# A change to a kernel

A Trainium2 kernel in raw Bass. Each change is traced through the code before it is run; then its result is given, and at the end why.

## The inputs

From the reference program:

~~~python
kernel_name = 'mk_hybrid_d2_jaxref_r8_12bae8'
~~~

The reference program's inputs, by name, type and shape:

~~~text
L0_attn_a_x: float32 [2, 512, 512]
L0_attn_a_w_q: float32 [512, 512]
L0_attn_a_w_k: float32 [512, 512]
L0_attn_a_w_v: float32 [512, 512]
L0_attn_a_w_o: float32 [512, 512]
L0_attn_b_W_in: float32 [2048, 512]
L0_attn_b_conv_w: float32 [1024, 4]
L0_attn_b_conv_b: float32 [1024]
L0_attn_b_W_x: float32 [64, 1024]
L0_attn_b_W_dt: float32 [1024, 32]
L0_attn_b_b_dt: float32 [1024]
L0_attn_b_A_log: float32 [1024, 16]
L0_attn_b_D: float32 [1024]
L0_attn_b_W_out: float32 [512, 1024]
L0_ffn_w_gate: float32 [1376, 512]
L0_ffn_b_gate: float32 [1376]
L0_ffn_w_up: float32 [1376, 512]
L0_ffn_b_up: float32 [1376]
L0_ffn_w_down: float32 [512, 1376]
L0_ffn_b_down: float32 [512]
L1_attn_a_wq: float32 [4096, 512]
L1_attn_a_wk: float32 [1024, 512]
L1_attn_a_wv: float32 [1024, 512]
L1_attn_a_wo: float32 [512, 4096]
L1_attn_b_w_gate: float32 [1376, 512]
L1_attn_b_w_up: float32 [1376, 512]
L1_attn_b_w_down: float32 [512, 1376]
L1_ffn_route_w: float32 [8, 512]
L1_ffn_A: float32 [8, 16, 512]
L1_ffn_Bw: float32 [8, 512, 16]
~~~

## The kernel

This version passes the check below. Parts that the changes do not touch are left out, as marked.

~~~python
from contextlib import ExitStack
import numpy as np
import concourse.bass as bass
from concourse import mybir
F32 = mybir.dt.float32
F32R = mybir.dt.float32r
I32 = mybir.dt.int32
BF16 = mybir.dt.bfloat16
ALU = mybir.AluOpType
ACT = mybir.ActivationFunctionType
AX = mybir.AxisListType
P = 128
B, L, H = 2, 512, 512
TT, HC = L // P, H // P
INTER = 1376
FK = -(-INTER // P)
D_IN, N_ST, R_DT, K_CONV = 1024, 16, 32, 4
DT = D_IN // P
A_HEADS, A_DK = 32, 16
G_KV, G_REP, G_HD = 8, 4, 128
GH = G_KV * G_REP
# ... lines 22 to 28 stand in the diff
TOPK = INTER // 2
TK_W = [512, 512, INTER - 1024]
LN_EPS, RMS_EPS = 1e-5, 1e-6
RING, RING_IN = 8, 4
HL = L // 2
QS = 8
NG = 4
SEG = HL + 1
G_RING = 3
def unit_names():
# ... lines 39 to 43 left out
    names += [(w, h) for h in range(G_KV * G_REP) for w in ("gq", "go")]
# ... lines 45 to 82 left out
def item_units(item):
    kind = item[0]
    if kind == "attn_qkv":
        return [("aq", m) for m in range(HC)] + [("ak", m) for m in range(HC)] + [("av", c) for c in range(HC)]
    if kind == "attn_out":
        return [("ao", c) for c in range(HC)]
    if kind == "fproj":
        return [("fg", item[2]), ("fu", item[2])]
    if kind == "fdown":
        return [("fd", item[2])]
    if kind == "mproj":
        return [("mx", i) for i in range(DT)]
    if kind == "mback":
        i = item[2]
        return ([("mg", i)] if i < DT else []) + ([("mo", i - 1)] if i else [])
    if kind == "gqa":
        out = [("gv", i) for i in range(2 * HC)] + [("gk", 0), ("gq", 0), ("gq", 1)]
        for h in range(GH):
            if h + 2 < GH:
                out.append(("gq", h + 2))
            if (h + 3) % G_REP == 0 and h + 3 < GH:
                out.append(("gk", (h + 3) // G_REP))
            if h % G_REP == 0 and h:
                out += [("go", h - G_REP + r) for r in range(G_REP)]
        return out + [("go", GH - G_REP + r) for r in range(G_REP)]
# ... lines 108 to 128 stand in the diff
        out[name] = (at, at + w)
        at += w
    return out, at
CONST, CONST_W = columns([("ident", P), ("mask", P), ("key_scale", P), ("cos", L), ("sin", L), ("rev", E)])
SMALL, SMALL_W = columns([("b_gate", FK), ("b_up", FK), ("conv_w", DT * K_CONV), ("conv_b", DT), ("b_dt", DT), ("D", DT),
                          ("A_log", DT * N_ST), ("W_x", DT * 64), ("W_dt", D_IN), ("route_A", HC * (E * R_LORA + E)), ("Bw", H)])
# ... lines 135 to 142 stand in the diff
g_v g_v_kept g_k g_q g_swap g_cos g_rot g_roped g_q_high g_k_split g_q_split g_scores g_shift g_exp g_p g_turned g_pT_act g_pT_dve
g_values g_hi g_lo g_out
l_h l_read l_wh l_turned l_kept l_out
k_bits k_cand k_count k_mask k_gate k_up k_silu k_up_kept k_abs k_masked k_turned k_hi k_lo k_acc
# ... lines 147 to 157 left out
def hybrid_layers(nc, x_d, units_d, const_d, small_d, bdown_d, out_d):
# ... lines 159 to 166 left out
    with ExitStack() as ctx:
# ... lines 168 to 171 left out
        stack_in = [s["a_stack_in_0"], s["a_stack_in_1"], s["a_stack_in_2"]]
        x_in = [s["x_in_0"], s["x_in_1"]]
        bc_in = [s["m_bc_in_0"], s["m_bc_in_1"]]
        max_in = [s["a_max_in_0"], s["a_max_in_1"]]
        stack_out = [s["a_stack_out_0"], s["a_stack_out_1"]]
# ... lines 177 to 185 left out
        x = sb("x_sb", [P, B, TT, H])
        hT_hi = sb("hT_hi", [P, B, HC, L], F32R)
        hT_lo = sb("hT_lo", [P, B, HC, L], F32R)
# ... lines 189 to 201 left out
        def cut(stage, words, parts=1, dt=F32):
            at = cuts.get(stage, 0)
            cuts[stage] = at + words
            base, size = areas["rows" if stage in ("n", "l", "m_rows") else "stages"]
            assert cuts[stage] <= size, (stage, cuts[stage])
# ... lines 207 to 223 stand in the diff
        m_bc = cut("m", 2 * N_ST * HL, 2 * N_ST)
        m_e, m_l, m_dt = cut("m_rows", 2 * HL, 2), cut("m_rows", 2 * HL, 2), cut("m_rows", 4 * HL, 4)
        m_v, m_dtx = cut("m", 2 * HL, 2), cut("m", 2 * HL, 2)
        m_dA, m_st = cut("m", 2 * NG * SEG, 2 * NG), cut("m", G_RING * NG * SEG, G_RING * NG)
# ... lines 228 to 237 left out
        g_k_hi, g_k_lo = f_hi, f_lo
        g_q_hi, g_q_lo = cut("g", 1024, 2, F32R), cut("g", 1024, 2, F32R)
        g_s0 = cut("g", P)
        g_pr = cut("g", TT * (TT + 1) // 2 * P)
# ... lines 242 to 248 stand in the diff
        k_s, k_u, k_abs = cut("k", TT * INTER, TT), cut("k", TT * INTER, TT), cut("k", TT * INTER, TT)
        k_eq = cut("k", INTER)
        k_junk = cut("k", INTER, 2, BF16)
        k_sign = k_eq[:, :].bitcast(BF16)
# ... lines 253 to 258 left out
        l_whT = cut("l", L)
        l_eq, l_rank, l_hot = cut("l", TT * E, TT), cut("l", TT * E, TT), cut("l", TT * E, TT)
        l_max, l_first = cut("l", TT), cut("l", TT)
        ps = ctx.enter_context(nc.psum_tensor("ps", [P, 8, 512], F32))
        def col(name, lo=0, hi=None):
            a, b = (CONST if name in CONST else SMALL)[name]
            t = const if name in CONST else small
            return t[:, a + lo:(a + hi if hi is not None else b)]
# ... lines 267 to 273 stand in the diff
            def did(ins, sem=None):
                sem = step if sem is None else sem
                ins.then_inc(sem, 1)
                made[sem.name] = made.get(sem.name, 0) + 1
                eng.wait_ge(sem, made[sem.name])
            def go(ins, sem=None):
                sem = step if sem is None else sem
                ins.then_inc(sem, 1)
                made[sem.name] = made.get(sem.name, 0) + 1
            def own(sem, back):
                if made.get(sem.name, 0) > back:
                    eng.wait_ge(sem, made[sem.name] - back)
            def need(sem, k=1):
                seen[sem.name] = seen.get(sem.name, 0) + k
                eng.wait_ge(sem, seen[sem.name])
            def reuse(name, sem, depth=1, step=1):
                uses[name] = uses.get(name, 0) + 1
                if uses[name] > depth:
                    eng.wait_ge(sem, step * (uses[name] - depth))
# ... lines 293 to 298 left out
            return dict(did=did, go=go, own=own, need=need, reuse=reuse, f_reuse=f_reuse, skip_f=skip_f)
        block = ctx.enter_context(nc.Block())
        @block.sync
        def _(sp):
            c = counting(sp)
            sp.dma_start(x[:, 0], x_d[0].rearrange("(t p) h -> p t h", p=P)).then_inc(x_in[0], 16)
            sp.dma_start(const[:, :], const_d).then_inc(s["const_in"], 16)
            at = {"u": 0, "bc": 0}
            def load_units(upto):
                while at["u"] < min(upto, len(order)):
                    u = at["u"]
                    if u >= RING_IN:
                        sp.wait_ge(s["unit_split"], u - RING_IN + 1)
                    sp.dma_start(w_in[:, u % RING_IN], units_d[UNIT_AT[order[u]]]).then_inc(unit_in[u % RING_IN], 16)
                    at["u"] += 1
            def load_bc(b, half, q):
                for r in (q * QS, q * QS + 4, N_ST + q * QS, N_ST + q * QS + 4):
                    sp.dma_start(m_bc[:, r:r + 4], bc_d[b, r:r + 4, half * HL:(half + 1) * HL].partition_broadcast(P))\
                        .then_inc(bc_in[q], 16)
            load_units(RING_IN)
            sp.dma_start(x[:, 1], x_d[1].rearrange("(t p) h -> p t h", p=P)).then_inc(x_in[1], 16)
            sp.dma_start(small[:, :], small_d).then_inc(s["small_in"], 16)
            sp.dma_start(bdown[:, :], bdown_d.partition_broadcast(P)).then_inc(s["bdown_in"], 16)
            for n, it in enumerate(items):
                nxt = first_unit[n] + len(item_units(it))
                b = it[1]
                if it[0] == "attn_qkv":
                    load_units(first_unit[n] + 2 * HC)
                    for qk in range(2):
                        for m in range(HC):
                            if qk:
# ... lines 330 to 358 stand in the diff
                    sp.wait_ge(s["m_bc_out"], 16 * (b + 1))
                    load_bc(b, 0, 0)
                    load_bc(b, 0, 1)
                elif it[0] == "scan" and it[2:] in ((0, DT - 1, 1), (1, 0, 0)):
                    load_units(first_unit[n] + RING_IN)
                    left = it[4] * QS // NG
                    sp.wait_ge(s["m_u"], (2 * b + 1) * DT * N_ST // NG - left)
                    sp.wait_ge(s["m_hc"], (2 * b + 1) * DT * N_ST // NG - left)
# ... lines 367 to 370 left out
            for b in range(B):
                sp.wait_ge(s["x_added"], row_done[b])
                sp.dma_start(out_d[b].rearrange("(t p) h -> p t h", p=P), x[:, b]).then_inc(s["x_out"], 16)
            sp.wait_ge(s["x_out"], 16 * B)
        @block.gpsimd
        def _(pool):
            c = counting(pool)
            need = c["need"]
            at, ropes = {"u": 0}, {"all": 0, "q": 0}
            pool.wait_ge(s["const_in"], 16)
            def split_units(upto):
                while at["u"] < min(upto, len(order)):
                    u = at["u"]
# ... lines 384 to 387 left out
                    c["did"](nc.gpsimd.tensor_scalar(w_hi[:, r], raw, 1.0, 1.0, ALU.mult, ALU.mult), s["unit_hi"])
                    c["did"](nc.gpsimd.tensor_tensor(w_lo[:, r], raw, w_hi[:, r].bitcast(F32), ALU.subtract), s["unit_split"])
                    at["u"] += 1
            for n, it in enumerate(items):
                if it[0] == "topk":
                    split_units(first_unit[n] + 2 * len(TK_W) * HC)
                    for t in range(TT):
                        need(s["k_mask"])
                        c["did"](nc.gpsimd.tensor_tensor(k_s[:, t], k_u[:, t], k_abs[:, t], ALU.mult), s["k_masked"])
                    split_units(first_unit[n] + len(item_units(it)))
                elif it[0] == "gqa":
                    names = item_units(it)
                    for k, name in enumerate(names):
                        if name[0] not in ("gk", "gq"):
                            continue
# ... lines 403 to 405 left out
                        c["did"](nc.gpsimd.tensor_tensor(sw, sw, col("sin"), ALU.mult), s["g_rot"])
                        ropes["all"] += 1
                        if name[0] == "gq":
                            need(s["g_q_high"])
                            r = ropes["q"] % 2
                            c["did"](nc.gpsimd.tensor_tensor(g_q_lo[:, r], g_qk[:, r], g_q_hi[:, r].bitcast(F32), ALU.subtract), s["g_q_split"])
# ... lines 412 to 414 left out
                    split_units(first_unit[n] + len(item_units(it)))
        @block.tensor
        def _(pe):
            c = counting(pe)
# ... lines 419 to 425 stand in the diff
                drains[sem.name] = drains.get(sem.name, 0) + 1
                drained[bank] = (sem, drains[sem.name])
                return ps[:, bank]
            def mm(out, lhsT, rhs, start, stop, sem=None):
                ins = T.matmul(out, lhsT, rhs, start=start, stop=stop)
                if sem is not None:
                    ins.then_inc(sem, 1)
                elif at["owed"]:
                    ins.then_inc(s["unit_used"], at["owed"])
                    at["owed"] = 0
            def mm3(out, lhi, llo, rhi, rlo, start, stop, sem=None):
                mm(out, llo, rhi, start, False)
                mm(out, lhi, rlo, False, False)
                mm(out, lhi, rhi, False, stop, sem)
            def turn(out, in_, sem=None):
                ins = T.transpose(out, in_, ident)
                if sem is not None:
                    ins.then_inc(sem, 1)
            def unit(name, ahead=0):
                u = at["u"] + ahead
# ... lines 446 to 448 left out
            def release(k=1):
                at["u"] += k
                at["owed"] += k
            def project(bank_ap, name, b, sem):
                hi, lo = unit(name)
                for k in range(HC):
                    w = slice(k * P, (k + 1) * P)
# ... lines 456 to 458 left out
            def rows(bank_ap, names, src_hi, src_lo, t, width, sem):
                for k in range(HC):
                    hi, lo = unit(names[k], k)
                    w = slice(t * P, (t + 1) * P)
                    mm3(bank_ap[:, 0:width], src_hi[:, k, w], src_lo[:, k, w], hi[:, 0:width], lo[:, 0:width],
                        k == 0, k == HC - 1, sem if k == HC - 1 else None)
            def turn_tiles(src, turned, drain):
                for k in range(HC):
                    o = claim(k, drain)
                    for t in range(TT):
                        turn(o[:, t * P:(t + 1) * P], src[:, t, k * P:(k + 1) * P], turned if t == TT - 1 else None)
# ... lines 470 to 473 left out
            def attn_qkv(b):
                for w in ("aq", "ak"):
                    for m in range(HC):
                        project(claim(4 + m % 2, s["a_lo"]), (w, m), b, s["a_proj"])
                for t in range(TT):
                    rows(claim(t, s["a_v_kept"]), [("av", k) for k in range(HC)], hT_hi[:, b], hT_lo[:, b], t, H, s["a_v"])
                release(HC)
# ... lines 481 to 528 stand in the diff
                need(s["o_lo"], HC)
                for t in range(TT):
                    rows(claim(4 + t % 2, s["x_added"]), [("ao", k) for k in range(HC)], a_oT_hi, a_oT_lo, t, H, s["a_out"])
                release(HC)
            def down(name, k, last, split, acc, kp=P):
                need(split)
                hi, lo = unit(name)
                for t in range(TT):
                    if k == 0:
                        claim(t, s["x_added"])
                    w = slice(t * P, (t + 1) * P)
# ... lines 540 to 542 left out
            def fproj(b, k):
                project(claim(4, s["f_gated"]), ("fg", k), b, s["f_gate"])
                project(claim(5, s["f_mul"]), ("fu", k), b, s["f_up"])
            def fdown(b, k):
                down(("fd", k), k, FK - 1, s["f_split"], s["f_acc"])
            def mproj(b):
                for i in range(DT):
                    project(claim(4 + i % 2, s["m_pad"]), ("mx", i), b, s["m_proj"])
            def mssm(b):
                need(s["m_silu"], DT)
                claim(6, s["m_ssm_kept"])
                for t in range(TT):
                    for i in range(DT):
                        mm(ps[:, 6, t * 64:(t + 1) * 64], m_xs[:, i, t * P:(t + 1) * P], col("W_x", i * 64, (i + 1) * 64),
                           i == 0, i == DT - 1, s["m_ssm"] if (t, i) == (TT - 1, DT - 1) else None)
            def mturn(b):
                need(s["m_rows"])
                o = claim(7, s["m_rows_kept"])
                for t in range(TT):
                    turn(o[0:64, t * P:(t + 1) * P], m_ssm[:, t], s["m_turned"] if t == TT - 1 else None)
            def scan_first(b):
                need(s["m_rows_kept"])
            def scan(b, half, i, q):
                def time_steps(i):
                    o = claim(6, s["m_dt_clip"])
                    for r in range(2):
                        mm(o[:, r * HL:(r + 1) * HL], col("W_dt", (i + r) * P, (i + r + 1) * P)[0:R_DT],
# ... lines 570 to 574 left out
                if q == 0:
                    if i % 2 and i + 1 < DT:
                        time_steps(i + 1)
                    claim(7, s["m_y_kept"])
                for g in range(q * QS // NG, (q + 1) * QS // NG):
                    need(s["m_hc"])
                    slot = scan_group(b, half, i, g) % G_RING * NG
                    for r in range(NG):
                        st = g * NG + r
                        mm(ps[:, 7, 0:HL], ident, m_st[:, slot + r, 1:SEG], st == 0, st == N_ST - 1, s["m_y"] if r == NG - 1 else None)
            def mback(b, i):
                if i < DT:
                    project(claim(4 + i % 2, s["f_gated"]), ("mg", i), b, s["f_gate"])
# ... lines 588 to 590 left out
            def gqa(b):
                for half in range(2):
                    for t in range(TT):
                        rows(claim(t, s["g_v_kept"]), [("gv", half * HC + k) for k in range(HC)], hT_hi[:, b], hT_lo[:, b], t, 512, s["g_v"])
                    release(HC)
                def claim_rope(bank):
                    o = claim(bank, s["g_swap"])
                    drains["g_swap"] += 1
                    drained[bank] = (s["g_swap"], drains["g_swap"])
# ... lines 600 to 604 left out
                def scores(h):
# ... lines 606 to 610 left out
                    for t in range(TT):
                        bank, at_s = g_bank[t]
# ... lines 613 to 666 left out
            def lora(b):
                for t in range(TT):
                    o = claim(4 + t // 2, s["l_read"]) if t % 2 == 0 else ps[:, 4 + t // 2]
                    a, w = t % 2 * EW, slice(t * P, (t + 1) * P)
# ... lines 671 to 674 left out
                o = claim(6, s["l_kept"])
                for t in range(TT):
                    turn(o[:, t * P:(t + 1) * P], l_wh[:, t], s["l_turned"] if t == TT - 1 else None)
                need(s["l_kept"])
                for t in range(TT):
                    mm(claim(t, s["x_added"]), l_whT[:, t * P:(t + 1) * P], col("Bw"), True, True, s["l_out"])
            def topk(b):
                for j, w in enumerate(TK_W):
                    for kind, sem, drain, bank in (("tg", s["k_gate"], s["k_silu"], 0), ("tu", s["k_up"], s["k_up_kept"], 4)):
                        for t in range(TT):
                            rows(claim(bank + t, drain), [(kind, j, k) for k in range(HC)], hT_hi[:, b], hT_lo[:, b], t, w, sem)
                        release(HC)
                need(s["k_masked"], TT)
                for k in range(FK + 1):
                    if k < FK:
                        kp = min(P, INTER - k * P)
                        o = claim(4 + k % 2, s["k_lo"])
                        for t in range(TT):
                            turn(o[0:kp, t * P:(t + 1) * P], k_s[:, t, k * P:k * P + kp], s["k_turned"] if t == TT - 1 else None)
# ... lines 694 to 705 left out
        def _(act):
            c = counting(act, s["act_step"])
            did, go, need, reuse = c["did"], c["go"], c["need"], c["reuse"]
            A = nc.scalar.activation
            heads_done = {"g": 0, "swap": 0, "counts": 0}
            def ln(b):
                need(s["ln_stat"])
                did(A(sd[:, :], mv[:, :, 1], ACT.Sqrt, bias=eps[:, 0:1]), s["ln_sqrt"])
                for k in range(HC):
                    need(s["ln_turned"])
                    did(A(hT_hi[:, b, k], ps[:, k], ACT.Copy), s["ln_hi"])
# ... lines 717 to 743 stand in the diff
                    did(A(a_oT_hi[:, k], ps[:, k], ACT.Copy), s["o_hi"])
            def fmul(b, k):
                need(s["f_gate"])
                reuse("f_g", s["f_mul"])
                did(A(f_g[:, :], ps[:, 4], ACT.Silu, bias=col("b_gate", k, k + 1)), s["f_gated"])
            def mproj(b):
                need(s["m_pad_zero"])
                for i in range(DT + 1):
                    if i < DT:
                        need(s["m_proj"])
                        reuse("m_pad", s["m_conv"], 2)
                        did(A(m_pad[:, i % 2, K_CONV - 1:K_CONV - 1 + L], ps[:, 4 + i % 2], ACT.Copy), s["m_pad"])
                    if i:
                        need(s["m_conv"])
                        did(A(m_xs[:, i - 1], m_acc[:, (i - 1) % 2], ACT.Silu), s["m_silu"])
            def mssm(b):
                need(s["m_rms_in"])
                did(A(m_rms, m_rms, ACT.Sqrt, bias=eps[:, 1:2]), s["m_rms_sqrt"])
            def mturn(b):
                need(s["m_turned"])
                did(A(m_ssmT[0:64, :], ps[0:64, 7], ACT.Copy), s["m_rows_kept"])
            def scan(b, half, i, q):
                def time_steps(i):
                    need(s["m_dt_pre"])
                    reuse("m_e", s["m_dt_sub"])
                    for r in range(2):
                        did(A(m_e[:, r], ps[:, 6, r * HL:(r + 1) * HL], ACT.Abs, bias=col("b_dt", i + r, i + r + 1)))
                    did(A(m_e, m_e, ACT.Exp, scale=-1.0), s["m_dt_exp"])
                    did(A(m_l, m_e, ACT.Ln, bias=1.0), s["m_dt_ln"])
# ... lines 773 to 776 left out
                for g in range(q * QS // NG, (q + 1) * QS // NG):
# ... lines 778 to 780 left out
                    for r in range(NG):
                        st = i * N_ST + g * NG + r
                        go(A(m_dA[:, n % 2 * NG + r, 1:SEG], m_dt[:, i % 4], ACT.Exp, scale=negA[:, st:st + 1]), s["m_dA"])
                if q == 0 and i % 2 and i + 1 < DT:
                    time_steps(i + 1)
            def mback(b, i):
                if i < DT:
                    need(s["f_gate"])
                    reuse("f_g", s["f_mul"])
                    did(A(f_g[:, :], ps[:, 4 + i % 2], ACT.Silu), s["f_gated"])
            def gqa(b):
                for half in range(2):
                    for t in range(TT):
                        need(s["g_v"])
                        did(A(g_v[:, t, half * 512:(half + 1) * 512], ps[:, t], ACT.Copy), s["g_v_kept"])
                def swap(bank):
                    need(s["g_cos"])
                    reuse("g_sw", s["g_roped"], 2)
                    sw = g_sw[:, heads_done["swap"] % 2]
                    heads_done["swap"] += 1
                    did(A(sw[0:64, :], ps[64:128, bank], ACT.Copy), s["g_swap"])
                    did(A(sw[64:128, :], ps[0:64, bank], ACT.Copy), s["g_swap"])
                def exp(t):
                    bank, at_s = g_bank[t]
# ... lines 805 to 808 left out
                    did(A(g_p[t], g_s0 if t == 0 else ps[:, bank, at_s:at_s + (t + 1) * P], ACT.Exp, bias=g_sh[:, t:t + 1],
                          scale=G_HD ** -0.5, accum_out=g_sum[:, t:t + 1]), s["g_exp"])
# ... lines 811 to 846 left out
            def topk(b):
                lo = 0
                for w in TK_W:
                    for t in range(TT):
                        need(s["k_gate"])
                        did(A(k_s[:, t, lo:lo + w], ps[:, t, 0:w], ACT.Silu), s["k_silu"])
                        did(A(k_abs[:, t, lo:lo + w], k_s[:, t, lo:lo + w], ACT.Abs), s["k_abs"])
                    lo += w
                first = heads_done["counts"]
                def one_bit(counts, cands):
                    act.wait_ge(s["k_cand"], cands + 1)
                    for r in range(2):
                        A(k_sign[:, r * INTER:(r + 1) * INTER], k_abs[:, 2 + r], ACT.Sign, bias=k_cand.bitcast(F32)[:, 2 + r:3 + r], scale=-1.0,
# ... lines 860 to 866 left out
                for k in range(FK):
# ... lines 868 to 870 left out
                    did(A(f_hi[0:kp, k % 2], ps[0:kp, 4 + k % 2], ACT.Copy), s["k_hi"])
# ... lines 872 to 874 left out
            for n, it in enumerate(items):
                if n == 1:
                    act.wait_ge(s["small_in"], 16)
                    did(A(negA[:, :], col("A_log"), ACT.Exp), s["negA_exp"])
# ... lines 879 to 884 left out
        def _(dve):
            c = counting(dve, s["dve_step"])
            did, go, need, reuse = c["did"], c["go"], c["need"], c["reuse"]
            V = nc.vector
            done = {"g": 0, "bits": 0, "cands": 0, "swap": 0}
            own, held = c["own"], []
            def split(hi, lo, src, sem):
                did(V.tensor_copy(hi, src))
                did(V.tensor_tensor(lo, src, hi.bitcast(F32), ALU.subtract), sem)
            def add_rows(b, t, bank):
                go(V.tensor_tensor(x[:, b, t], x[:, b, t], ps[:, bank], ALU.add), s["x_added"])
            def ln(b):
                own(s["x_added"], 0)
                for t in range(TT):
                    go(V.bn_stats(stat[:, t], x[:, b, t]))
                own(s["dve_step"], 0)
                for t in range(TT - 1):
                    go(V.bn_aggr(mv[:, t], stat[:, t]))
                did(V.bn_aggr(mv[:, TT - 1], stat[:, TT - 1]), s["ln_stat"])
                need(s["ln_sqrt"])
                did(V.reciprocal(sd[:, :], sd[:, :]))
                for t in range(TT):
                    go(V.tensor_scalar(xn[:, t], x[:, b, t], mv[:, t, 0:1], sd[:, t:t + 1], ALU.subtract, ALU.mult), s["ln_rows"])
                for k in range(HC):
                    need(s["ln_hi"])
                    go(V.tensor_tensor(hT_lo[:, b, k], ps[:, k], hT_hi[:, b, k].bitcast(F32), ALU.subtract), s["ln_lo"])
            def attn_qkv(b):
# ... lines 912 to 953 stand in the diff
                    did(V.tensor_tensor(a_oT_lo[:, k], ps[:, k], a_oT_hi[:, k].bitcast(F32), ALU.subtract), s["o_lo"])
                for t in range(TT):
                    need(s["a_out"])
                    add_rows(b, t, 4 + t % 2)
# ... lines 958 to 961 left out
            def fmul(b, k):
# ... lines 963 to 967 left out
                did(V.scalar_tensor_tensor(f_s[:, :], ps[:, 5], col("b_up", k, k + 1), f_g[:, :], ALU.add, ALU.mult), s["f_mul"])
# ... lines 969 to 973 left out
            def mproj(b):
                did(V.memset(m_pad[:, :, 0:K_CONV - 1], 0.0), s["m_pad_zero"])
                for i in range(DT):
# ... lines 977 to 981 left out
                    did(V.tensor_scalar(acc, m_pad[:, i % 2, 0:L], w[0], col("conv_b", i, i + 1), ALU.mult, ALU.add))
                    for j in range(1, K_CONV):
                        did(V.scalar_tensor_tensor(acc, m_pad[:, i % 2, j:j + L], w[j], acc, ALU.mult, ALU.add),
                            s["m_conv"] if j == K_CONV - 1 else None)
            def mssm(b):
                need(s["m_ssm"])
                did(V.tensor_copy(m_ssm, ps[:, 6, 0:TT * 64].rearrange("p (t f) -> p t f", t=TT)), s["m_ssm_kept"])
                did(V.tensor_tensor(m_sq, m_ssm, m_ssm, ALU.mult))
                parts = ((0, R_DT), (R_DT, R_DT + N_ST), (R_DT + N_ST, R_DT + 2 * N_ST))
                for k, (lo, hi) in enumerate(parts):
                    ms = m_rms[:, k * TT:(k + 1) * TT]
                    did(V.reduce_sum(ms, m_sq[:, :, lo:hi], AX.X))
                    did(V.tensor_scalar(ms, ms, 1.0 / (hi - lo), None, ALU.mult), s["m_rms_in"] if k == 2 else None)
                need(s["m_rms_sqrt"])
                did(V.reciprocal(m_rms, m_rms))
                for k, (lo, hi) in enumerate(parts):
                    did(V.tensor_tensor(m_ssm[:, :, lo:hi], m_ssm[:, :, lo:hi], across(m_rms[:, k * TT:(k + 1) * TT], hi - lo),
                                        ALU.mult), s["m_rows"] if k == 2 else None)
            def scan(b, half, i, q):
                tokens = slice(half * HL, (half + 1) * HL)
                def time_steps_1(i):
                    need(s["m_dt_exp"])
                    for r in range(2):
                        go(V.tensor_scalar(m_dt[:, i % 4 + r], ps[:, 6, r * HL:(r + 1) * HL], col("b_dt", i + r, i + r + 1), 0.0,
                                           ALU.add, ALU.max), s["m_dt_clip"] if r else None)
                    did(V.tensor_scalar(m_v, m_e, 1.0, 1.0, ALU.add, ALU.subtract))
                    did(V.tensor_tensor(m_v, m_v, m_e, ALU.subtract))
                def time_steps_2(i):
                    dt = m_dt[:, i % 4:i % 4 + 2]
                    need(s["m_dt_ln"])
                    did(V.tensor_tensor(m_v, m_l, m_v, ALU.subtract), s["m_dt_sub"])
                    did(V.tensor_tensor(dt, dt, m_v, ALU.add))
                    did(V.tensor_tensor(m_dtx, dt, m_xs[:, i:i + 2, tokens], ALU.mult), s["m_dtx"])
# ... lines 1015 to 1019 left out
                def inputs(half, i, g):
                    n = scan_group(b, half, i, g)
                    slot = n % G_RING * NG
# ... lines 1023 to 1026 left out
                    if half:
                        at = i * N_ST + g * NG
# ... lines 1029 to 1031 left out
                def following(g):
                    at = (half * DT + i) * (N_ST // NG) + g + 1
# ... lines 1034 to 1041 left out
                for g in range(q * QS // NG, (q + 1) * QS // NG):
                    n = scan_group(b, half, i, g)
                    slot, dA = n % G_RING * NG, n % 2 * NG
# ... lines 1045 to 1061 left out
                    if half == 0:
                        at = i * N_ST + g * NG
# ... lines 1064 to 1079 left out
            def gqa(b):
                def times_cos(out, bank, sem):
# ... lines 1082 to 1099 left out
                def top(t, src=None):
                    bank, at_s = g_bank[t]
                    return V.reduce_max(g_max[:, t:t + 1], ps[:, bank, at_s:at_s + (t + 1) * P] if src is None else src, AX.X)
                def shifts(t):
                    pair = slice(t, t + 2)
# ... lines 1105 to 1181 left out
            def topk(b):
# ... lines 1183 to 1195 left out
                def one_bit(j, cands, steps, counts):
# ... lines 1197 to 1202 left out
                    V.tensor_scalar(k_ok[:, 0:2], k_cnt[:, 0:2], TOPK - 0.5, -1.0, ALU.is_lt, ALU.mult).then_inc(s["k_bits"], 1)
                    dve.wait_ge(s["k_count"], counts + 2)
                    V.tensor_scalar(k_ok[:, 2:4], k_sum, 2.0 * TOPK - INTER - 0.5, -1.0, ALU.is_lt, ALU.mult).then_inc(s["k_bits"], 1)
# ... lines 1206 to 1265 left out
def unit_block(name, w):
    def out_tile(m, rows):
        part = np.zeros((P, H), np.float32)
        part[:rows.shape[0]] = rows
        return part.T.reshape(HC, P, P).transpose(1, 0, 2).reshape(P, HC * P)
    def in_rows(cols):
        part = np.zeros((P, 512), np.float32)
        part[:cols.shape[1], :cols.shape[0]] = cols.T
        return part
    kind, k = name[0], name[1]
    r = slice(k * P, (k + 1) * P)
    if kind in ("aq", "ak", "fg", "fu", "mx", "gq", "gk"):
# ... lines 1278 to 1282 left out
    if kind in ("av", "ao", "fd", "mo", "go", "td"):
# ... lines 1284 to 1346 left out
~~~

## The check

Each version is built for the chip and then run in the instruction-level simulator with its race detector on. The run must end, and the outputs must be finite and agree with the reference within bounds. A version can fail by a data race, a semaphore race, a deadlock, NaN or inf, wrong values, a read of memory that it has not written, or a refusal by the build. The simulator fills memory that was never written with NaN and refuses most reads of bytes that still belong to an earlier tile.

## Change 1, to the kernel above

~~~diff
--- before.py
+++ after.py
@@ -22,7 +22,9 @@
 SYS, IMG = 35, 107
 E, R_LORA = 8, 16
 EW = E * R_LORA + E
-A_LEAD = 3
+A_QUADS = A_HEADS // 4
+A_ROWS = 3 * A_DK
+A_LAG = 6
 A_VW = 32
 BITS = 5
 ARENA = 19300
@@ -108,21 +110,8 @@
     if kind == "topk":
         return [(w, j, c) for j in range(len(TK_W)) for w in ("tg", "tu") for c in range(HC)] + [("td", k) for k in range(FK)]
     return []
-def attention_banks():
-    banks, n = {}, 0
-    for g in range(-A_LEAD, A_HEADS):
-        for r in range(TT):
-            if g + A_LEAD < A_HEADS:
-                banks[g + A_LEAD, r] = n % 2
-                n += 1
-            if r == 1 and turns_maxima(g):
-                banks["maxima", (g + 1) // 2] = n % 2
-                n += 1
-    return banks
 def scan_group(b, half, i, g):
     return ((2 * b + half) * DT + i) * (N_ST // NG) + g
-def turns_maxima(g):
-    return g % 2 == 1 and 0 <= (g + 1) // 2 < A_HEADS // 2
 def columns(widths):
     at, out = 0, {}
     for name, w in widths:
@@ -135,8 +124,8 @@
 SEMS = """const_in small_in bdown_in x_in_0 x_in_1 x_out unit_in_0 unit_in_1 unit_in_2 unit_in_3
 unit_hi unit_split unit_used consts_ready eps_set negA_exp dve_step act_step x_added
 ln_stat ln_sqrt ln_rows ln_turned ln_hi ln_lo
-a_proj a_hi a_lo a_stack_out_0 a_stack_out_1 a_stack_in_0 a_stack_in_1 a_stack_in_2 a_v a_v_kept a_ones
-a_scores a_max a_max_split a_max_turned a_max_rows a_max_in_0 a_max_in_1 a_scores_T a_exp a_values a_quad_kept a_quad_turned a_normed o_turned o_hi o_lo a_out
+a_proj a_hi a_lo a_stack_out_0 a_stack_out_1 a_stack_in_0 a_stack_in_1 a_stack_in_2 a_v a_v_kept a_ones a_kept_ones
+a_scores a_max a_max_split a_max_turned a_max_rows a_max_in_0 a_max_in_1 a_ones_in a_scores_T a_exp a_values a_quad_kept a_quad_turned a_normed o_turned o_hi o_lo a_out
 f_gate f_up f_gated f_mul f_split f_acc
 m_proj m_pad_zero m_pad m_conv m_silu m_ssm m_ssm_kept m_rms_in m_rms_sqrt m_rows m_turned m_rows_kept m_bc_out m_bc_in_0 m_bc_in_1
 m_dt_pre m_dt_exp m_dt_ln m_dt_clip m_dt_sub m_dtx m_dA m_u m_h m_hc m_y m_y_kept
@@ -207,17 +196,17 @@
             t = nc.alloc_sbuf_tensor_at(f"{stage}_{at}", [P, words * 4 // mybir.dt.size(dt)], dt, offset=base + 4 * at, align_bytes=4)
             return t[:, :] if parts == 1 else t[:, :].rearrange("p (a c) -> p a c", a=parts)
         xn = cut("n", TT * H, TT)
-        a_hi, a_lo = cut("a", 1024, 2, F32R), cut("a", 1024, 2, F32R)
         a_v = cut("a", TT * A_HEADS * A_VW, TT)
         a_q, a_k = cut("a", 3 * 1024, 6, F32R), cut("a", 3 * 1024, 6, F32R)
+        a_hi, a_lo = a_q[:, 4:6], a_k[:, 4:6]
         a_o = cut("a", TT * H, TT)
-        a_max = cut("a", 16, 2)
-        a_max_hl = cut("a", 32, 2, F32R)
+        a_max = cut("a", 32, 2)
+        a_max_hl = cut("a", 64, 2, F32R)
         a_max_T = cut("a", 2 * P, 2)
         a_inv = cut("a", 16)
         a_quad = cut("a", L)
         cuts["a_out"] = cuts["a"]
-        a_pT = cut("a", 2 * TT * L, 2)
+        a_pT = cut("a", 8 * L, 8)
         a_oT_hi, a_oT_lo = cut("a_out", HC * L, HC, F32R), cut("a_out", HC * L, HC, F32R)
         m_xs = cut("m", DT * L, DT)
         cuts["m_front"] = cuts["m"]
@@ -242,7 +231,6 @@
         g_p = [g_pr[:, t * (t + 1) // 2 * P:(t + 1) * (t + 2) // 2 * P] for t in range(TT)]
         g_bank = [(0, 0), (0, P), (1, 0), (2, 0)]
         g_out_bank = [6, 3, 7, 3]
-        a_bank = attention_banks()
         g_pT = cut("g", TT * L, TT)
         g_a_hi, g_a_lo = cut("g", G_REP * L, G_REP, F32R), cut("g", G_REP * L, G_REP, F32R)
         g_max, g_sh, g_sum, g_inv = cut("g", TT), cut("g", TT), cut("g", TT), cut("g", TT)
@@ -267,7 +255,7 @@
         def across(ap, n):
             return ap.unsqueeze(ap.ndim).broadcast_to(list(ap.shape) + [n])
         ident = col("ident")
-        stack_d = nc.dram_tensor("stack_scratch", (B, 2, 4, A_HEADS, A_DK, L), F32, kind="Internal").ap()
+        stack_d = nc.dram_tensor("stack_scratch", (B, 2, 3, A_HEADS, A_DK, L), F32, kind="Internal").ap()
         bc_d = nc.dram_tensor("bc_scratch", (B, 2 * N_ST, L), F32, kind="Internal").ap()
         def counting(eng, step=None):
             made, seen, uses = {}, {}, {}
@@ -330,29 +318,35 @@
                                 load_units(first_unit[n] + 2 * HC + m + 1)
                             for part, sem, src in ((0, s["a_hi"], a_hi), (1, s["a_lo"], a_lo)):
                                 c["need"](sem)
-                                for r in range(2):
-                                    slot = 2 * part + r if qk == 0 else 2 * r + part
+                                for slot in (((0, 1), (2,)), ((0, 2), (1,)))[qk][part]:
                                     sp.dma_start(stack_d[b, qk, slot, 8 * m:8 * m + 8].rearrange("h r t -> (h r) t"), src[:, m % 2].bitcast(F32))\
                                         .then_inc(stack_out[m % 2], 16)
                     load_units(nxt)
                 elif it[0] == "attn_heads":
                     for r in range(2):
-                        sp.wait_ge(stack_out[r], 4 * 16 * HC * (b + 1))
-                    def load_pair(j):
+                        sp.wait_ge(stack_out[r], 3 * 16 * HC * (b + 1))
+                    def load_quad(j):
                         if j > 2:
-                            sp.wait_ge(s["a_scores_T"], 2 * A_HEADS * b + 4 * (j - 2))
+                            sp.wait_ge(s["a_scores_T"], 4 * A_HEADS * b + 16 * (j - 2))
                         for qk, dst in ((0, a_q), (1, a_k)):
-                            for h in range(2):
-                                sp.dma_start(dst[0:64, j % 3 * 2 + h].bitcast(F32), stack_d[b, qk, :, 2 * j + h])\
+                            for h in range(4):
+                                row = h % 2 * 64
+                                sp.dma_start(dst[row:row + A_ROWS, j % 3 * 2 + h // 2].bitcast(F32), stack_d[b, qk, :, 4 * j + h])\
                                     .then_inc(stack_in[j % 3], 16)
-                    for j in range(3):
-                        load_pair(j)
-                    for j in range(A_HEADS // 2):
+                    load_quad(0)
+                    c["need"](s["a_ones"])
+                    for row in (A_ROWS, 64 + A_ROWS):
+                        sp.dma_start(a_k[row:row + 2].bitcast(F32), a_quad[0:2].unsqueeze(1).broadcast_to([2, 6, L])).then_inc(s["a_ones_in"], 16)
+                    load_quad(1)
+                    load_quad(2)
+                    for j in range(A_QUADS):
                         c["need"](s["a_max_rows"])
-                        sp.dma_start(a_q[64:66, j % 3 * 2:j % 3 * 2 + 2].rearrange("p s t -> p (s t)").bitcast(F32), a_max_T[0:16, j % 2])\
-                            .then_inc(max_in[j % 2], 16)
-                        if 1 <= j and j + 2 < A_HEADS // 2:
-                            load_pair(j + 2)
+                        for h in range(2):
+                            row = h * 64 + A_ROWS
+                            sp.dma_start(a_q[row:row + 2, j % 3 * 2:j % 3 * 2 + 2].rearrange("p s t -> p (s t)").bitcast(F32),
+                                         a_max_T[16 * h:16 * h + 16, j % 2]).then_inc(max_in[j % 2], 16)
+                        if 1 <= j and j + 2 < A_QUADS:
+                            load_quad(j + 2)
                 elif it[0] == "mturn":
                     c["need"](s["m_rows_kept"])
                     sp.dma_start(bc_d[b], m_ssmT[R_DT:R_DT + 2 * N_ST, :]).then_inc(s["m_bc_out"], 16)
@@ -419,7 +413,7 @@
             need = c["need"]
             T = nc.tensor
             drains, drained = {}, {}
-            at = {"u": 0, "owed": 0, "stacks": [0, 0, 0], "maxima": [0, 0]}
+            at = {"u": 0, "owed": 0, "stacks": [0, 0, 0], "maxima": [0, 0], "ones": 0}
             def claim(bank, sem):
                 if bank in drained:
                     pe.wait_ge(*drained[bank])
@@ -481,48 +475,57 @@
                 need(s["a_v_kept"], TT)
             def attn_heads(b):
                 if b == 0:
-                    need(s["a_ones"], 2 * TT + 1)
-                for g in range(-A_LEAD, A_HEADS + 2):
-                    for r in range(TT):
-                        n = g + A_LEAD
-                        w = slice(r * P, (r + 1) * P)
-                        if n < A_HEADS:
-                            slot = n % 6
-                            if n % 2 == 0 and r == 0:
-                                at["stacks"][n // 2 % 3] += 64
-                                pe.wait_ge(stack_in[n // 2 % 3], at["stacks"][n // 2 % 3])
-                            mm(claim(a_bank[n, r], s["a_max"]), a_q[0:64, slot, w], a_k[0:64, slot], True, True, s["a_scores"])
-                        if r == 1 and turns_maxima(g):
-                            j = (g + 1) // 2
-                            need(s["a_max_split"])
-                            turn(claim(a_bank["maxima", j], s["a_max_rows"])[0:16, 0:P], a_max_hl[:, j % 2].bitcast(F32), s["a_max_turned"])
-                        if 0 <= g < A_HEADS:
-                            if g % 2 == 0 and r == 0:
-                                at["maxima"][g // 2 % 2] += 16
-                                pe.wait_ge(max_in[g // 2 % 2], at["maxima"][g // 2 % 2])
-                            bank = 2 + r // 2 * 2
-                            if r % 2 == 0:
-                                if bank + 1 in drained:
-                                    pe.wait_ge(*drained[bank + 1])
-                                claim(bank, s["a_exp"])
-                                drained[bank + 1] = drained[bank]
-                            mm(ps[:, bank + r % 2], a_k[0:66, g % 6, w], a_q[0:66, g % 6], True, True, s["a_scores_T"] if r % 2 else None)
-                        if 0 < g <= A_HEADS:
-                            head = g - 1
-                            bank, rows_at = 6 + head // 4 % 2, head % 4 * A_VW
-                            if r % 2 == 0:
-                                need(s["a_exp"])
-                            if (head % 4, r) == (0, 0):
-                                claim(bank, s["a_quad_kept"])
-                            ins = T.matmul(ps[rows_at:rows_at + A_VW, bank], a_v[:, r, head * A_VW:(head + 1) * A_VW],
-                                           a_pT[:, head % 2, r * L:(r + 1) * L], start=r == 0, stop=r == TT - 1,
-                                           tile_position=(0, rows_at))
-                            if r == TT - 1:
-                                ins.then_inc(s["a_values"], 1)
-                        if g % 4 == 1 and g > 4 and r == 2:
-                            o = claim(6 + (g - 5) // 4 % 2, s["a_normed"])
-                            for t in range(TT):
-                                turn(o[:, t * P:(t + 1) * P], a_quad[:, t * P:(t + 1) * P], s["a_quad_turned"] if t == TT - 1 else None)
+                    need(s["a_kept_ones"], 2 * TT)
+                def maxima(k):
+                    j, bank = k // TT - 1, 6 + (k // TT - 1) % 2
+                    if k % TT == 0 and 0 <= j < A_QUADS:
+                        need(s["a_max_split"])
+                        turn(claim(bank, s["a_max_rows"])[0:32, 0:P], a_max_hl[:, j % 2].bitcast(F32), s["a_max_turned"])
+                for k in range(TT * A_QUADS + A_LAG + 3):
+                    j, r = k // TT, k % TT
+                    w = slice(r * P, (r + 1) * P)
+                    if j < A_QUADS:
+                        if r == 0:
+                            at["stacks"][j % 3] += 8 * 16
+                            pe.wait_ge(stack_in[j % 3], at["stacks"][j % 3])
+                        for pair in range(2):
+                            slot, bank = j % 3 * 2 + pair, pair * 2
+                            claim(bank, s["a_max"])
+                            for h in range(2):
+                                rows_in = slice(64 * h, 64 * h + A_ROWS)
+                                mm(ps[:, bank + h], a_q[rows_in, slot, w], a_k[rows_in, slot], True, True, s["a_scores"] if h else None)
+                    kT = k - A_LAG
+                    j, r = kT // TT, kT % TT
+                    w = slice(r * P, (r + 1) * P)
+                    for pair in range(2):
+                        if 0 <= kT < TT * A_QUADS:
+                            if kT == 0:
+                                at["ones"] += 32
+                                pe.wait_ge(s["a_ones_in"], at["ones"])
+                            if r == 0 and pair == 0:
+                                at["maxima"][j % 2] += 32
+                                pe.wait_ge(max_in[j % 2], at["maxima"][j % 2])
+                            slot = j % 3 * 2 + pair
+                            for h in range(2):
+                                rows_in = slice(64 * h, 64 * h + A_ROWS + 2)
+                                mm(claim(4 + h, s["a_exp"]), a_k[rows_in, slot, w], a_q[rows_in, slot], True, True, s["a_scores_T"])
+                        if pair == 0:
+                            maxima(k)
+                    kV = k - A_LAG - 1
+                    j, r = kV // TT, kV % TT
+                    if 0 <= kV < TT * A_QUADS:
+                        need(s["a_exp"], 4)
+                        if r == 0:
+                            claim(6 + j % 2, s["a_quad_kept"])
+                        for h in range(4):
+                            ins = T.matmul(ps[h * A_VW:(h + 1) * A_VW, 6 + j % 2], a_v[:, r, (4 * j + h) * A_VW:(4 * j + h + 1) * A_VW],
+                                           a_pT[:, kV % 2 * 4 + h], start=r == 0, stop=r == TT - 1, tile_position=(0, h * A_VW))
+                        ins.then_inc(s["a_values"], 1)
+                    kQ = k - A_LAG - 5
+                    if kQ >= 0 and kQ % TT == 0:
+                        o = claim(6 + kQ // TT % 2, s["a_normed"])
+                        for t in range(TT):
+                            turn(o[:, t * P:(t + 1) * P], a_quad[:, t * P:(t + 1) * P], s["a_quad_turned"] if t == TT - 1 else None)
             def attn_out(b):
                 need(s["a_normed"], A_HEADS // 4)
                 turn_tiles(a_o, s["o_turned"], s["o_lo"])
@@ -717,27 +720,36 @@
             def attn_qkv(b):
                 for m in range(2 * HC):
                     need(s["a_proj"])
-                    reuse(f"a_hi{m % 2}", stack_out[m % 2], 1, 4 * 16)
+                    reuse(f"a_hi{m % 2}", stack_out[m % 2], 1, 3 * 16)
                     did(A(a_hi[:, m % 2], ps[:, 4 + m % 2], ACT.Copy), s["a_hi"])
                 for t in range(TT):
                     need(s["a_v"])
                     did(A(a_v[:, t].rearrange("p (h d) -> p h d", h=A_HEADS)[:, :, 0:A_DK], ps[:, t].rearrange("p (h d) -> p h d", h=A_HEADS), ACT.Copy),
                         s["a_v_kept"])
             def attn_heads(b):
-                for g in range(-A_LEAD, A_HEADS):
-                    if turns_maxima(g):
-                        j = (g + 1) // 2
+                def maxima(k):
+                    j, bank = k // TT - 1, 6 + (k // TT - 1) % 2
+                    if k % TT == 0 and 0 <= j < A_QUADS:
                         need(s["a_max_turned"])
-                        reuse(f"max_in{j % 2}", max_in[j % 2], 1, 16)
-                        did(A(a_max_T[0:16, j % 2], ps[0:16, a_bank["maxima", j], 0:P], ACT.Copy), s["a_max_rows"])
-                    if g < 0:
-                        continue
-                    for r in range(2):
-                        need(s["a_scores_T"])
-                        if g > 1 or b:
-                            act.wait_ge(s["a_values"], A_HEADS * b + max(g - 1, 0))
-                        did(A(a_pT[:, g % 2, r * 1024:(r + 1) * 1024], ps[:, 2 + 2 * r:4 + 2 * r].rearrange("p a c -> p (a c)"), ACT.Exp,
-                              scale=A_DK ** -0.5), s["a_exp"])
+                        reuse(f"max_in{j % 2}", max_in[j % 2], 1, 2 * 16)
+                        go(A(a_max_T[0:32, j % 2], ps[0:32, bank, 0:P], ACT.Copy), s["a_max_rows"])
+                for k in range(TT * A_QUADS + A_LAG + 3):
+                    kQ = k - A_LAG - 5
+                    if kQ >= 0 and kQ % TT == 0:
+                        quad = kQ // TT
+                        act.wait_ge(s["a_values"], TT * (A_QUADS * b + quad + 1))
+                        reuse("a_quad", s["a_quad_turned"])
+                        go(A(a_quad, ps[:, 6 + quad % 2], ACT.Copy), s["a_quad_kept"])
+                    kT = k - A_LAG
+                    for pair in range(2):
+                        if 0 <= kT < TT * A_QUADS:
+                            if kT > 1 or b:
+                                act.wait_ge(s["a_values"], TT * A_QUADS * b + max(kT - 1, 0))
+                            for h in range(2):
+                                need(s["a_scores_T"])
+                                go(A(a_pT[:, kT % 2 * 4 + pair * 2 + h], ps[:, 4 + h], ACT.Exp, scale=A_DK ** -0.5), s["a_exp"])
+                        if pair == 0:
+                            maxima(k)
             def attn_out(b):
                 for k in range(HC):
                     need(s["o_turned"])
@@ -912,42 +924,39 @@
                 if b == 0:
                     heads = a_v.rearrange("p t (h d) -> p t h d", h=A_HEADS)
                     for t in range(TT):
-                        did(V.memset(heads[:, t, :, A_DK:A_DK + 1], 1.0), s["a_ones"])
-                        did(V.memset(heads[:, t, :, A_DK + 1:A_VW], 0.0), s["a_ones"])
+                        go(V.memset(heads[:, t, :, A_DK:A_DK + 1], 1.0), s["a_kept_ones"])
+                        go(V.memset(heads[:, t, :, A_DK + 1:A_VW], 0.0), s["a_kept_ones"])
                 for m in range(2 * HC):
                     need(s["a_hi"])
-                    reuse(f"a_lo{m % 2}", stack_out[m % 2], 1, 4 * 16)
+                    reuse(f"a_lo{m % 2}", stack_out[m % 2], 1, 3 * 16)
                     did(V.tensor_tensor(a_lo[:, m % 2], ps[:, 4 + m % 2], a_hi[:, m % 2].bitcast(F32), ALU.subtract), s["a_lo"])
+            def norm(quad):
+                need(s["a_quad_turned"])
+                o = ps[:, 6 + quad % 2].rearrange("p (t h d) -> p t h d", t=TT, h=4)
+                did(V.reciprocal(a_inv.rearrange("p (t h) -> p t h", t=TT), o[:, :, :, A_DK]))
+                did(V.tensor_tensor(a_o[:, :, 64 * quad:64 * quad + 64].rearrange("p t (h d) -> p t h d", h=4), o[:, :, :, 0:A_DK],
+                                    across(a_inv.rearrange("p (t h) -> p t h", t=TT), A_DK), ALU.mult), s["a_normed"])
             def attn_heads(b):
-                if b == 0:
-                    did(V.memset(a_k[64:66, :, :].bitcast(F32), 1.0), s["a_ones"])
-                for g in range(-A_LEAD, A_HEADS + 3):
-                    n = g + A_LEAD
-                    for r in range(TT):
-                        if n < A_HEADS:
+                go(V.memset(a_quad, 1.0), s["a_ones"])
+                for k in range(TT * A_QUADS + A_LAG + 3):
+                    kN = k - A_LAG - 6
+                    if kN >= 0 and kN % TT == 0:
+                        norm(kN // TT)
+                    j, r = k // TT, k % TT
+                    if j < A_QUADS:
+                        if r == 0:
+                            own(s["a_max_split"], 1)
+                        for pair in range(2):
                             need(s["a_scores"])
-                            if n % 2 == 0 and r == 0:
-                                own(s["a_max_split"], 0)
-                            k = n % 2 * TT + r
-                            go(V.reduce_max(a_max[:, n // 2 % 2, k:k + 1], ps[:, a_bank[n, r]], AX.X), s["a_max"])
-                        if r == 0 and g > 4 and g % 4 == 1:
-                            quad = (g - 5) // 4
-                            dve.wait_ge(s["a_values"], A_HEADS * b + g - 1)
-                            reuse("a_quad", s["a_quad_turned"])
-                            did(V.tensor_copy(a_quad, ps[:, 6 + quad % 2]), s["a_quad_kept"])
-                        if r == 0 and g > 4 and g % 4 == 2:
-                            quad = (g - 6) // 4
-                            need(s["a_quad_turned"])
-                            o = ps[:, 6 + quad % 2].rearrange("p (t h d) -> p t h d", t=TT, h=4)
-                            did(V.reciprocal(a_inv.rearrange("p (t h) -> p t h", t=TT), o[:, :, :, A_DK]))
-                            did(V.tensor_tensor(a_o[:, :, 64 * quad:64 * quad + 64].rearrange("p t (h d) -> p t h d", h=4), o[:, :, :, 0:A_DK],
-                                                across(a_inv.rearrange("p (t h) -> p t h", t=TT), A_DK), ALU.mult), s["a_normed"])
-                    if n < A_HEADS and n % 2 == 1:
-                        top, hl = a_max[:, n // 2 % 2], a_max_hl[:, n // 2 % 2]
-                        own(s["a_max"], 0)
-                        reuse("a_max_hl", s["a_max_turned"], 2)
-                        did(V.tensor_scalar(hl[:, 0:8], top, -1.0, None, ALU.mult))
-                        did(V.scalar_tensor_tensor(hl[:, 8:16], top, -1.0, hl[:, 0:8].bitcast(F32), ALU.mult, ALU.subtract), s["a_max_split"])
+                            top = a_max[:, j % 2].rearrange("p (h c) -> p h c", h=2)[:, :, pair * TT + r]
+                            go(V.reduce_max(top, ps[:, pair * 2:pair * 2 + 2], AX.X), s["a_max"])
+                        if r == TT - 1:
+                            top = a_max[:, j % 2].rearrange("p (h c) -> p h c", h=2)
+                            hl = a_max_hl[:, j % 2].rearrange("p (h l c) -> p h l c", h=2, l=2)
+                            own(s["a_max"], 0)
+                            reuse("a_max_hl", s["a_max_turned"], 2)
+                            did(V.tensor_scalar(hl[:, :, 0], top, -1.0, None, ALU.mult))
+                            go(V.scalar_tensor_tensor(hl[:, :, 1], top, -1.0, hl[:, :, 0].bitcast(F32), ALU.mult, ALU.subtract), s["a_max_split"])
             def attn_out(b):
                 for k in range(HC):
                     need(s["o_hi"])
~~~

### Trace

1. The hunks in diff order.
- Constants: `A_LEAD` goes; `A_QUADS=8`, `A_ROWS=48` and `A_LAG=6` come in.
- `attention_banks` and `turns_maxima` are removed.
- Semaphores `a_kept_ones` and `a_ones_in` are added.
- Buffers: `a_hi, a_lo` become slots 4:6 of `a_q, a_k`; `a_max`, `a_max_hl` and `a_pT` are reshaped; `a_bank` goes.
- `stack_d` has 3 slots instead of 4.
- SP: stack stores, `load_quad`, two DMAs of ones per batch and two max DMAs per quad.
- PE: `attn_heads` is rewritten with banks 0-3 for scores, 4-5 for transposed scores, and 6-7 for maxima, values and turns.
- ACT: exps, `a_max_T`, and the copy to `a_quad` (formerly DVE).
- DVE: the memsets, `norm`, and reduce over two banks.

2. Space. Stage "a" in words: `a_v` 4096, `a_q`+`a_k` 6144, `a_o` 2048, small tiles 32+64+256+16, `a_quad` 512, total 13168; `a_pT` adds 4096, giving 17264. The old total was 15168+4096=19264. It shrinks, so the assert in `cut` is no tighter.

3. Stack slots. For q, hi goes to 0 and 1, lo to 2; for k, hi goes to 0 and 2, lo to 1. The 48-row product is hi·hi + qhi·klo + qlo·khi. Each m makes 3 DMAs, 48 increments; each parity sees HC=4 of them per b, so `3 * 16 * HC * (b + 1)` and `reuse(..., 1, 3 * 16)` agree.

4. Does the alias of `a_hi` with quad 2's slots race? The quad 2 load and the ones DMA are issued after both `stack_out` waits, so every stack store has finished reading. For b=1, ACT's write follows `need(s["a_proj"])`, behind PE's b=0 reads in PE order (the Trainium skill's tensor engine page says matmuls start and complete in program order). This closes.

5. Loads. `load_quad` sends 8 DMAs, 128 increments; PE adds `8 * 16`. Slot reuse for quad j waits for `128*b + 16*(j-2)` on `a_scores_T`; PE makes 4 per kT, 16 per quad, so quads 0..j-3 are done. For j=3 the wait is 16, met when PE finishes k=9, and quad 3 is needed at k=12. No cycle there.

6. Maxima. `a_max_hl[:, j%2]` holds 32 columns ordered (h, l, c). Its transpose gives 16 rows per h, sent to rows 48:50 and 112:114. The two DMAs make 32; PE adds 32 under `if r == 0 and pair == 0`, once per quad, and ACT's reuse step is `2 * 16`. These agree.

7. Banks 6/7. Quad j's maxima go to bank 6+j%2 at k=4j+4, its values at k=4j+7..4j+10, its turn at k=4j+11; quad j+2's maxima come at k=4j+12 after `claim` waits for `a_normed`. DVE's `norm(j)` is first in its k=4j+12 trip. For j=0 that is 4, 7..10, 11, 12; for j=7 it is 32, 35..38, 39, with norm at k=40, the loop's last trip (range 41). No overlap.

8. Banks 0-3 and row tiles. Does the h pair share a bank from different row tiles? h=0 writes bank `pair * 2`, h=1 the next; transposed scores use 4 and 5. Distinct banks, so the collision that the skill's PSUM page describes for row tiles does not arise. `claim` covers only the even bank, but `a_max` counts one reduce over both, so waiting for it frees both. Each value matmul is in its own column quadrant.

9. `a_pT` halves. The write at kT waits for `32*b + kT-1` values, covering kV up to kT-2, the previous reader of that half. PE's values at k use kV=kT-1, exped in the preceding trip. This closes.

10. Ones rows: who writes `a_k[48:50]` and `a_k[112:114]`, and does PE's wait match? DVE: `go(V.memset(a_quad, 1.0), s["a_ones"])`, once per b. SP: `c["need"](s["a_ones"])`, then `for row in (A_ROWS, 64 + A_ROWS):` one DMA each with `.then_inc(s["a_ones_in"], 16)`. That is 2 × 16 = 32 per b: 32 after b=0, 64 only after b=1.

11. PE's wait stands inside `for pair in range(2):`
`if kT == 0:` / `at["ones"] += 32` / `pe.wait_ge(s["a_ones_in"], at["ones"])`.
Unlike the maxima test on the next line, it has no `pair == 0`. `at["ones"]` starts at 0. At k=6, kT=0, b=0:
- pair 0: `at["ones"]`=32, wait ≥ 32, met; two transposed-score matmuls issue into banks 4 and 5.
- `maxima(6)`: 6 % 4 is 2, nothing.
- pair 1: `kT == 0` is still true; `at["ones"]`=64, wait ≥ 64. The semaphore stays at 32.

12. Can something else lift `a_ones_in` to 64? The only printed increments are those two DMAs. The b=1 pair is issued only after SP passes `stack_out` ≥ 3·16·4·2, which needs b=1's projections from PE, queued behind the stuck wait. SP itself stops earlier: at j=1 it needs a second `a_max_rows`, which follows PE's turn at k=8. ACT stops at k=6, pair 1, wanting a third `a_scores_T`. DVE consumes k=6's scores, then waits for k=7's. Nobody can advance.

13. Remaining places. `a_kept_ones` counts 8, matching `need(..., 2 * TT)`. DVE's `own(s["a_max_split"], 1)` covers the split two quads back. `a_quad` is rewritten by ACT only after `a_values`, which follows the ones wait. How the builder sets the row tile for operands starting at partition 64 is not visible; by the skill's tensor engine page the start partition 64 is a legal row tile.

14. Weighing. Data layout, bank rotation and the other counts hold. The one fault met on every schedule is the doubled `a_ones_in` target: PE waits for 64 in batch 0's first transposed-score trip while only 32 can come. The forecast is a hang early in the first attention stage.

Verdict before the run: it deadlocks (chance of passing: 3 in 100).

### Result

The version deadlocked.

~~~text
DeadlockException: Deadlock detected!
simulate(): machine quiescent with 15 timeline(s) still parked — deadlock:
  Core 0: SP waits for ACT, ACT waits for PE, PE waits for SP.
  The program has branches, so an instruction said to be still to come may never run.
  Core 0: SP is stuck at I-218 (DMACopy, kernel.py:346): a_max_rows (Sem141) is 1 and must be >= 2. ACT I
~~~

## Trying a fix

Steps 11 and 12 found it: SP's line, `a_max_rows` at 1 needing 2, is the outer end of the circle; PE's wait for 64 on `a_ones_in` closes it. The message is cut at ACT. The target must rise once per batch, so the test needs `pair == 0`.

~~~diff
--- before.py
+++ after.py
@@ -500,5 +500,5 @@
                     for pair in range(2):
                         if 0 <= kT < TT * A_QUADS:
-                            if kT == 0:
+                            if kT == 0 and pair == 0:
                                 at["ones"] += 32
                                 pe.wait_ge(s["a_ones_in"], at["ones"])
~~~

PE now asks for 32 in batch 0 and 64 in batch 1, exactly what SP's two DMAs per batch supply. Pair 1 follows pair 0 in PE order, so its ones rows are covered too. No space or other count changes. The run now reaches the later trips for the first time: exp halves, the shared banks 6 and 7, the aliased `a_hi` and `a_lo`. A race hidden there is the remaining risk, a moderate one. Chance of passing: 86 in 100.

The patched version passed the check.

The run confirms the count in the simulator; the patched version was not run on a chip. The patch cures the fault and gives up no overlap, since it adds no wait. By the same count, moving the `kT == 0` test with its increment and wait ahead of `for pair in range(2):` would also serve; that form was not run. In the forecast, "for the first time" is false of the aliased `a_hi` and `a_lo`: batch 0 had already written them, and `load_quad(2)` stands before the stuck DMA.

## Why change 1 failed

The rule comes from the code: a semaphore wait passes only if the increments already made and those that can still be made while it waits together reach its value. Before the change, PE waited once, ahead of its head loop, with `need(s["a_ones"], 2 * TT + 1)` under `if b == 0:`, so no inner loop could raise the target again.

A chip would hang too: the Trainium skill's debugging page lists unsatisfiable semaphore waits among the causes of kernel hangs.

The trace in hindsight. The forecast of a hang early in the first attention stage was right. Step 11 decided it, and step 12's account of where SP stops agrees with the message. Step 13 left one doubt resting on unseen builder behaviour, the row tile for operands that start at partition 64; the patched version keeps those operands and passes, which settles it for the check only.

To carry over. For a wait with a running target, count how often the code raises the target up to each wait, and compare the sum with the increments that can be made without that wait passing; here the neighbouring maxima wait had `pair == 0` and the ones wait lacked it.
